# A change to a kernel

A Trainium2 kernel in raw Bass. Each change is traced through the code before it is run; then its result is given, and at the end why.

## The inputs

From the reference program:

~~~python
kernel_name = 'mk_adaln_ffn_d4_seqx_r4_2518c5'
~~~

The reference program's inputs, by name, type and shape:

~~~text
x: float32 [4, 512, 512]
fside_BxSxS_0: float32 [4, 512, 512]
cond_512: float32 [4, 128]
L0_cond_w: float32 [512]
L0_cond_u: float32 [512]
L0_ffn_w1: float32 [2048, 512]
L0_ffn_b1: float32 [2048]
L0_ffn_ln_g: float32 [2048]
L0_ffn_ln_b: float32 [2048]
L0_ffn_w2: float32 [512, 2048]
L0_ffn_b2: float32 [512]
L1_cond_w: float32 [512]
L1_cond_u: float32 [512]
L1_ffn_w_up: float32 [1024, 512]
L1_ffn_w_down: float32 [512, 1024]
L2_cond_w: float32 [512]
L2_cond_u: float32 [512]
L2_ffn_W_gate: float32 [8, 512]
L2_ffn_w_gate_proj: float32 [8, 512, 256]
L2_ffn_w_up_proj: float32 [8, 512, 256]
L2_ffn_w_down_proj: float32 [8, 256, 512]
L3_cond_w: float32 [512]
L3_cond_u: float32 [512]
L3_ffn_SU_ug: float32 [512]
L3_ffn_SU_dp: float32 [2048]
L3_ffn_Wscale_ug: float32 [4096]
L3_ffn_Wscale_dp: float32 [512]
L3_ffn_W_up: float32 [2048, 512]
L3_ffn_W_gate: float32 [2048, 512]
L3_ffn_W_down: float32 [512, 2048]
~~~

## The kernel

This version passes the check below. Parts that the changes do not touch are left out, as marked.

~~~python
from contextlib import ExitStack
import concourse.bass as bass
from concourse import mybir
F32 = mybir.dt.float32
F32R = mybir.dt.float32r
BF16 = mybir.dt.bfloat16
U32 = mybir.dt.uint32
ALU = mybir.AluOpType
ACT = mybir.ActivationFunctionType
AXIS = mybir.AxisListType
ds = bass.ds
P = 128
LAYERS = 4
BATCH, TIME, CH = 4, 512, 512
TOK = BATCH * TIME
CT = CH // P
TILES = TOK // P
TPB = TIME // P
# ... lines 19 to 22 left out
NCHUNK = 8
# ... lines 24 to 30 left out
BACK = 3
# ... lines 32 to 36 left out
def pipeline(eng, schedule, n, unroll=2, back=BACK, peel=0):
    schedule = [entry if len(entry) == 3 else entry + (1,) for entry in schedule]
    deepest = max(lag for _, lag, _ in schedule)
    back *= max(every for _, _, every in schedule)
    lead = -(-max(deepest + back, peel) // unroll) * unroll
    bodies = (n - lead) // unroll
    def step(j, base, u, peeled):
        for op, lag, every in schedule:
            if (u - lag) % every or peeled and not 0 <= j - lag < n:
                continue
            if every == 1:
                op(j - lag, (u - lag) % unroll)
            else:
                number = (u - lag) // every
                op(base(every) + number, number % (unroll // every))
    for j in range(lead):
        step(j, lambda every: 0, j, True)
    if bodies > 0:
        with eng.Fori(0, bodies) as r:
            for u in range(unroll):
                step(r * unroll + (lead + u), lambda every: r * (unroll // every) + lead // every, u, False)
    for j in range(lead + max(bodies, 0) * unroll, n + deepest):
        step(j, lambda every: 0, j, True)
# ... lines 60 to 82 left out
def wait(eng, event, i):
    if isinstance(i, int) and i < 0:
        return
    eng.wait_ge(event.sem, event.after(i))
def wait_dma(eng, slots, i, slot):
    if isinstance(i, int) and i < 0:
        return
    eng.wait_ge(slots[slot].sem, slots[slot].after(i - slot * slots[slot].per // len(slots)))
def up_to_last(i):
    return min(i, TILES - 1) if isinstance(i, int) else i
def done(instruction, event):
    instruction.then_inc(event.sem, event.step)
# ... lines 95 to 97 left out
def setup_tables(core, c, d):
    nc = core.nc
    E = core.event
    with ExitStack() as s:
# ... lines 102 to 133 left out
        def _(eng):
# ... lines 135 to 141 left out
            done(eng.tensor_scalar(half_tf[:, :], tf[:, :], 0.5, 0.5, ALU.mult, ALU.add), vec)
            done(eng.tensor_scalar(neg_gain4[:, :], tf[:, :], -0.2, -0.8, ALU.mult, ALU.add), vec)
# ... lines 144 to 165 left out
class DownTransform:
# ... lines 167 to 172 left out
    def E(self, name):
        return self.e.setdefault(name, self.core.event(f"{self.name}_{name}"))
    def on(self, eng, stage):
        return lambda i, slot: stage(eng, i, slot % 2)
    def load(self, eng, i, p):
        wait(eng, self.E("lo"), i - 2)
        done(eng.dma_start(self.a[p][:, :], self.src(i)), self.loaded[p])
    def high(self, eng, i, p):
        wait_dma(eng, self.loaded, i, p)
        wait(eng, self.E("product"), i - 2)
        wait(eng, self.E("lo"), i - 2)
        done(eng.activation(self.hi[p][:, :], self.a[p][:, :], ACT.Copy), self.E("hi"))
    def low(self, eng, i, p):
        wait(eng, self.E("hi"), i)
        wait(eng, self.E("product"), i - 2)
        done(eng.tensor_tensor(self.lo[p][:, :], self.a[p][:, :], self.hi[p][:, :].bitcast(F32), ALU.subtract),
             self.E("lo"))
# ... lines 190 to 207 left out
class Ternary:
# ... lines 209 to 212 left out
    def load(self, eng, i):
        wait(eng, self.signed, i - 2)
        done(eng.dma_start(self.raw[i % 2], self.parts[i][0]), self.loaded[i % 2])
    def round(self, eng, i):
# ... lines 217 to 219 left out
        done(eng.tensor_scalar(raw, raw, inv[:, column:column + 1], ROUND, ALU.mult, ALU.add), self.rounded)
# ... lines 221 to 224 left out
    def two_per_step(self, eng, stage):
        def op(i, slot):
            if isinstance(i, int) and 2 * i < len(self.parts):
                stage(eng, 2 * i)
                stage(eng, 2 * i + 1)
        return op
class Wkv:
    def __init__(self, core, scope, c, fside, out, layer, slots, gate=None, preloads=()):
# ... lines 233 to 239 left out
        buf = lambda n: [core.sb(scope, f"wkv{layer}_{n}{p}", [P, TIME], F32) for p in range(slots)]
        self.k, self.ek, self.eu, self.ekv = buf("k"), buf("ek"), buf("eu"), buf("ekv")
        self.fd, self.bd, self.fn, self.bn = buf("fd"), buf("bd"), buf("fn"), buf("bn")
    def E(self, name):
        return self.e.setdefault(name, self.core.event(f"wkv_{name}"))
    def on(self, eng, stage):
        return lambda i, slot: stage(eng, i, slot % self.slots)
    def load(self, eng, i, p):
        wait(eng, self.E("num"), i - self.slots)
        done(eng.dma_start(self.k[p][:, :], self.fside[:, ds(i * TIME, TIME)]), self.k_in[p])
    def cap(self, eng, i, p):
# ... lines 251 to 255 left out
        done(eng.tensor_scalar(self.eu[p][:, :], self.k[p][:, :], self.u[:, ds(i, 1)], 30.0, ALU.add, ALU.min),
             self.E("capped"))
    def exps(self, eng, i, p):
        if "exps" in self.preloads:
# ... lines 260 to 262 left out
        done(eng.activation(self.eu[p][:, :], self.eu[p][:, :], ACT.Exp), self.E("exps"))
    def products(self, eng, i, p):
        wait(eng, self.E("exps"), i)
        wait(eng, self.E("newton"), i - self.slots)
        done(eng.tensor_tensor(self.ekv[p][:, :], self.ek[p][:, :], self.k[p][:, :], ALU.mult), self.E("ekv"))
        done(eng.tensor_tensor(self.eu[p][:, :], self.eu[p][:, :], self.ek[p][:, :], ALU.subtract), self.E("extra"))
        wait(eng, self.E("extra"), i)
        wait(eng, self.E("ekv"), i)
        done(eng.tensor_tensor(self.k[p][:, :], self.eu[p][:, :], self.k[p][:, :], ALU.mult), self.E("extra_v"))
    def scans(self, eng, i, values, forward, backward):
        decay = self.decay[:, ds(i, 1)].to_broadcast([P, TIME])
        eng.tensor_tensor_scan(forward[:, :], decay, values[:, :], 0.0, op0=ALU.mult, op1=ALU.add)
        return eng.tensor_tensor_scan(backward[:, ::-1], decay, values[:, ::-1], 0.0, op0=ALU.mult, op1=ALU.add)
    def scan_d(self, eng, i, p):
        wait(eng, self.E("exps"), i)
        wait(eng, self.E("ratio"), i - self.slots)
        done(self.scans(eng, i, self.ek[p], self.fd[p], self.bd[p]), self.E("scan_d"))
    def scan_n(self, eng, i, p):
        wait(eng, self.E("ekv"), i)
        wait(eng, self.E("num"), i - self.slots)
        wait_dma(eng, self.sent, i - self.slots, p)
        done(self.scans(eng, i, self.ekv[p], self.fn[p], self.bn[p]), self.E("scan_n"))
    def den(self, eng, i, p):
        fd = self.fd[p][:, :]
        wait(eng, self.E("scan_d"), i)
        done(eng.tensor_tensor(fd, fd, self.bd[p][:, :], ALU.add), self.E("both"))
        wait(eng, self.E("both"), i)
        wait(eng, self.E("extra"), i)
        done(eng.tensor_tensor(fd, fd, self.eu[p][:, :], ALU.add), self.E("den"))
        wait(eng, self.E("den"), i)
        done(eng.tensor_scalar(fd, fd, 1e-8, None, ALU.max), self.E("den_max"))
    def num(self, eng, i, p):
        fn = self.fn[p][:, :]
        wait(eng, self.E("scan_n"), i)
        done(eng.tensor_tensor(fn, fn, self.bn[p][:, :], ALU.add), self.E("both_n"))
        wait(eng, self.E("both_n"), i)
        wait(eng, self.E("extra_v"), i)
        done(eng.tensor_tensor(fn, fn, self.k[p][:, :], ALU.add), self.E("num"))
# ... lines 301 to 308 left out
        done(eng.activation(r0, r0, ACT.Exp, scale=-1.0), self.E("recip"))
    def divide(self, eng, i, p):
# ... lines 311 to 313 left out
        done(eng.tensor_tensor(bd, self.fd[p][:, :], r0, ALU.mult), self.E("residual"))
        wait(eng, self.E("residual"), i)
        done(eng.scalar_tensor_tensor(bd, bd, 2.0, r0, ALU.subtract, ALU.mult), self.E("newton"))
        wait(eng, self.E("newton"), i)
        wait(eng, self.E("num"), i)
        done(eng.scalar_tensor_tensor(fn, fn, self.neg_gain[:, ds(i, 1)], bd, ALU.mult, ALU.mult), self.E("ratio"))
    def gated(self, eng, i, p):
        fn = self.fn[p][:, :]
        wait(eng, self.E("ratio"), i)
        done(eng.tensor_tensor(fn, self.gate[:, ds(i * TIME, TIME)], fn, ALU.mult), self.E("gated"))
    def store(self, eng, i, p):
        wait(eng, self.E("ratio") if self.gate is None else self.E("gated"), i)
        done(eng.dma_start(self.out[:, ds(i * TIME, TIME)], self.fn[p][:, :]), self.sent[p])
# ... lines 327 to 332 left out
def front(core, c, d, z_out, down_mid):
# ... lines 334 to 337 left out
    E = lambda n: e.setdefault(n, core.event(f"front_{n}"))
    x_in, gate_done = core.event("x_loaded", 16), core.event("gate_done")
    raw_in = [core.event(f"front_raw{p}", 32, 2) for p in range(2)]
    with ExitStack() as s:
# ... lines 342 to 354 left out
        block = s.enter_context(nc.Block())
        @block.sync
        def _(eng):
            def load_raw(i, slot):
                p = slot % 2
                wait(eng, E("abs_sum"), i - 2)
                eng.dma_start(raw[p][:, 0:2 * W12].rearrange("p (w n) -> p w n", w=2),
                              d["w12"][:, :, ds(i * W12, W12)]).then_inc(raw_in[p].sem, 16)
                eng.dma_start(raw[p][:, 2 * W12:].rearrange("p (w n) -> p w n", w=2),
                              d["wud"][:, :, ds(i * WUD, WUD)]).then_inc(raw_in[p].sem, 16)
            def load_x(i, slot):
                if isinstance(i, int) and i == 0:
                    done(eng.dma_start(c["x"][:, :, :].rearrange("p k t -> p (k t)"), d["x"]), x_in)
            pipeline(eng, [(w.on(eng, w.load), 0), (load_x, 0), (dt.on(eng, dt.load), 0), (load_raw, 0),
                           (dt.on(eng, dt.store), 1), (w.on(eng, w.store), 3)], UNITS, SLOTS, SLOTS)
            for k in range(NP):
                tern.load(eng, k)
            w.stored(eng)
            dt.all_stored(eng)
        @block.tensor
        def _(eng):
            def abs_sum(i, slot):
                wait(eng, E("abs"), i)
                n = 2 * W12 + 2 * WUD
                for k in range(0, n, 512):
                    last = eng.matmul(p_sum[:, k:k + 512], c["ones"][:, :], raw[slot % 2][:, k:k + 512],
                                      start=isinstance(i, int) and i == 0, stop=isinstance(i, int) and i == UNITS - 1)
                done(last, E("abs_sum"))
            pipeline(eng, [(abs_sum, 1), (dt.on(eng, dt.product), 1)], UNITS, SLOTS, SLOTS)
        @block.scalar
        def _(eng):
            def gates(i, slot):
                if isinstance(i, int) and i == 1:
                    wait(eng, x_in, 0)
                    for k in range(CT):
                        done(eng.activation(gate[:, k * TOK:(k + 1) * TOK], c["x"][:, k, :], ACT.Sigmoid), gate_done)
                    eng.preload_act_table_set(EXP_LN_TABLES)
            def absolute(i, slot):
# ... lines 393 to 399 stand in the diff
        @block.gpsimd
        def _(eng):
            def gated(i, slot):
                wait(eng, gate_done, CT - 1)
                w.gated(eng, i, slot)
            pipeline(eng, [(gated, 3), (w.on(eng, w.products), 0), (w.on(eng, w.num), 1)], UNITS, SLOTS, SLOTS)
        @block.vector
        def _(eng):
            pipeline(eng, [(w.on(eng, w.cap), 0), (w.on(eng, w.scan_n), 1), (dt.on(eng, dt.low), 1),
                           (w.on(eng, w.scan_d), 0), (w.on(eng, w.den), 1), (w.on(eng, w.divide), 2)],
                     UNITS, SLOTS, SLOTS)
            wait(eng, E("abs_sum"), UNITS - 1)
            at = 0
            for k, width in enumerate((W12, W12, WUD, WUD)):
                done(eng.tensor_reduce(sums[:, k:k + 1], p_sum[:, at:at + width], AXIS.X, ALU.add), E("sums"))
                at += width
            wait(eng, E("sums"), 3)
            for k, total in ((0, P * CT * FF0), (2, P * CT * FF1)):
                done(eng.tensor_scalar(c["wscales"][:, k:k + 2], sums[:, k:k + 2], 1.0 / total, EPS, ALU.mult, ALU.max),
                     E("scales"))
            wait(eng, E("scales"), 1)
            done(eng.reciprocal(c["wscale_inv"][:, :], c["wscales"][:, :]), E("inverse"))
            wait(eng, E("inverse"), 0)
            for k in range(NP):
                tern.round(eng, k)
    w.finish()
    dt.finish()
def layer0(core, c, d, z_in, w, tern):
    nc = core.nc
    e = {}
    def E(name):
        return e.setdefault(name, core.event(f"row_{name}"))
    FT = FF0 // P
    PEEL = len(tern.parts) // 2
    W2_PARTS = 8
    z_loaded = core.dma_event("row_z")
    rows_in = core.event("l0_rows", 16)
    with ExitStack() as s:
# ... lines 438 to 457 left out
        def _(eng):
            for k in rows:
                done(eng.dma_start(rows[k][:, :], d[f"l0_{k}"].to_broadcast([P, rows[k].shape[1]])), rows_in)
            def load(i, p):
# ... lines 462 to 464 left out
            pipeline(eng, [(tern.two_per_step(eng, tern.load), 0), (load, 0), (w.on(eng, w.load), 0),
# ... lines 466 to 468 left out
        def _(eng):
# ... lines 470 to 500 left out
            def down(i, p):
# ... lines 502 to 508 left out
                done(last, E("down"))
# ... lines 510 to 515 left out
            pipeline(eng, [(rows_of_z, 0), (cols_of_q1, 0), (up, 0), (down, 3), (cols_of_q2, 2), (cols_of_y, 3)], TILES)
        @block.scalar
        def _(eng):
# ... lines 519 to 527 left out
            def silu(i, p):
                wait(eng, E("a"), i)
                done(eng.activation(a[p][:, :], a[p][:, :], ACT.Silu), E("silu"))
            def gelu(i, p):
                wait(eng, E("silu"), i)
# ... lines 533 to 547 left out
            def q2_cols(i, p):
                wait(eng, E("cols_of_q2"), i)
                wait(eng, E("down"), i - 2)
# ... lines 551 to 553 left out
            pipeline(eng, [(tern.two_per_step(eng, tern.sign), 0), (squares1, 0), (squares3, 2), (q2_cols, 3), (q1_cols, 0),
                           (w.on(eng, w.exps), 0), (silu, 0), (gelu, 0), (squares2, 0), (w.on(eng, w.recip), 0)], TILES, peel=PEEL)
        @block.gpsimd
        def _(eng):
# ... lines 558 to 569 left out
            def shift(i, p):
                wait(eng, E("gain"), i)
                done(eng.tensor_tensor(n[p][:, :], n[p][:, :], rows["b"][:, :], ALU.add), E("n"))
            wait(eng, rows_in, 3)
            pipeline(eng, [(rsqrt1, 0), (gain, 1), (rsqrt3, 2), (w.on(eng, w.products), 0), (shift, 1),
                           (w.on(eng, w.num), 0), (rsqrt2, 0)], TILES)
        @block.vector
        def _(eng):
            def mean_square(out, ss, width, i, p, ready, name, last_use):
                wait(eng, E(ready), i)
                wait(eng, E(last_use), i - 2)
                done(eng.tensor_scalar(out[p][:, :], ss[p][:, :], 1.0 / width, EPS, ALU.mult, ALU.add), E(name + "_v"))
# ... lines 582 to 600 left out
            def quant1(i, p):
# ... lines 602 to 604 left out
                done(eng.tensor_scalar(qm1[p][:, :], p_z[:, :], c1[p][:, :], ROUND, ALU.mult, ALU.add), E("qm1"))
            def biased(i, p):
# ... lines 607 to 609 left out
                done(eng.scalar_tensor_tensor(a[p][:, :], p_a[:, :], dq1[p][:, :], rows["b1"][:, :], ALU.mult, ALU.add),
# ... lines 611 to 616 left out
            def centred(i, p):
                wait(eng, E("rstd"), i)
                wait(eng, E("cols_of_q2"), i - 2)
                done(eng.tensor_scalar(n[p][:, :], a[p][:, :], mean[p][:, :], rstd[p][:, :], ALU.add, ALU.mult), E("t"))
# ... lines 621 to 625 left out
            def quant2(i, p):
# ... lines 627 to 629 left out
                done(eng.tensor_scalar(n[p][:, :], n[p][:, :], c3[p][:, :], ROUND, ALU.mult, ALU.add), E("qm2"))
            def q2_cols(i, p):
                wait(eng, E("cols_of_q2"), i)
                wait(eng, E("down"), i - 2)
                done(eng.tensor_scalar(qt2[p][:, FF0 // 2:], p_a[:, FF0 // 2:], -ROUND, None, ALU.add), E("qt2b"))
            def y_out(i, p):
                wait(eng, E("down"), i)
                wait(eng, E("cols_of_y"), i - 2)
                done(eng.scalar_tensor_tensor(y[p][:, :], p_y[:, :], dq3[p][:, :], rows["b2"][:, :], ALU.mult, ALU.add),
                     E("y"))
            def residual(i, p):
                wait(eng, E("cols_of_y"), i)
                done(eng.tensor_tensor(x_tile(i), x_tile(i), t3(p_x[:, :]), ALU.add), E("x"))
            wait(eng, rows_in, 3)
            pipeline(eng, [(tern.two_per_step(eng, tern.round), 0), (centred, 1), (max1, 0), (quant1, 0),
                           (w.on(eng, w.cap), 0), (max3, 2), (w.on(eng, w.divide), 1), (biased, 0),
                           (w.on(eng, w.scan_d), 0), (w.on(eng, w.scan_n), 0), (quant2, 2), (w.on(eng, w.den), 0),
                           (y_out, 3), (negative_mean, 0), (q2_cols, 2), (residual, 3), (deviation, 0)],
# ... lines 648 to 651 left out
def layer1(core, c, d, ratio, w, down_mid, down_full):
    nc = core.nc
    e = {}
    def E(name):
        return e.setdefault(name, core.event(f"row_{name}"))
    OT = FF1 // P
    r_in = core.dma_event("row_ratio")
    with ExitStack() as s:
# ... lines 660 to 687 left out
        def _(eng):
            done(eng.dma_start(h16_raw[:, :], d["had_tiles"]), h16_in)
            def load(i, p):
                wait(eng, E("z"), i - 2)
                done(eng.dma_start(t3(rt[p][:, :]), ratio.rearrange("p (k t) -> p k t", k=CT)[:, :, ds(i * P, P)]),
                     r_in[p])
            pipeline(eng, [(load, 0), (w.on(eng, w.load), 0), (dt.on(eng, dt.load), 0), (dt.on(eng, dt.store), 3),
# ... lines 695 to 698 left out
        def _(eng):
# ... lines 700 to 745 left out
            def down(i, p):
# ... lines 747 to 751 left out
                done(last, E("down"))
# ... lines 753 to 759 left out
            pipeline(eng, [(cols_of_q2, 3), (hadamard_z, 1), (hadamard_h0, 2), (cols_of_q1, 1), (hadamard_h1, 2),
                           (up, 1), (down, 3), (cols_of_y, 4), (dt.on(eng, dt.product), 1)], TILES)
        @block.scalar
        def _(eng):
# ... lines 764 to 790 left out
            def y_out(i, p):
                wait(eng, E("down"), i)
# ... lines 793 to 797 left out
            pipeline(eng, [(y_out, 4), (dt.on(eng, dt.evacuate), 2), (dt.on(eng, dt.high), 0), (w.on(eng, w.recip), 1),
                           (round1, 1), (q1_cols, 1), (w.on(eng, w.exps), 0), (gate_row, 0), (round2, 2), (relu_h, 1),
                           (split_z, 0)], TILES)
        @block.gpsimd
        def _(eng):
# ... lines 803 to 811 left out
            pipeline(eng, [(square, 2), (w.on(eng, w.num), 1), (w.on(eng, w.products), 0), (gated, 0)], TILES)
        @block.vector
        def _(eng):
# ... lines 815 to 842 left out
            def low_h(i, p):
# ... lines 844 to 853 left out
            def q2_cols(i, p):
                wait(eng, E("cols_of_q2"), i)
                wait(eng, E("down"), i - 2)
                done(eng.tensor_scalar(qt2[p][:, :], p_u[:, :], -ROUND, None, ALU.add), E("qt2"))
            def residual(i, p):
                wait(eng, E("cols_of_y"), i)
                done(eng.tensor_tensor(x_tile(i), x_tile(i), t3(p_x[:, :]), ALU.add), E("x"))
# ... lines 861 to 863 left out
            pipeline(eng, [(low_h, 2), (quant1, 1), (q2_cols, 3), (residual, 5), (w.on(eng, w.cap), 0), (x_copy, 0),
                           (w.on(eng, w.divide), 1), (w.on(eng, w.scan_d), 0), (quant2, 2), (w.on(eng, w.scan_n), 0),
                           (dt.on(eng, dt.low), 0), (w.on(eng, w.den), 0), (low_z, 0)], TILES)
# ... lines 867 to 871 left out
class Chain:
    def __init__(self, core, name, length):
        self.event, self.length, self.n = core.event(name), length, 0
    def __call__(self, eng, instruction, i):
        k = self.n % self.length
        self.n += 1
        instruction.then_inc(self.event.sem, 1)
        eng.wait_ge(self.event.sem, i * self.length + (self.event.base + k + 1))
class LayerInput:
    def __init__(self, core, scope, c, d, layer, ratio, weights_t, banks):
        self.core, self.c, self.d, self.layer, self.ratio, self.weights_t = core, c, d, layer, ratio, weights_t
        self.zhi = core.sb(scope, f"zhi{layer}", [P, CT, TOK], F32R)
        self.zlo = core.sb(scope, f"zlo{layer}", [P, CT, TOK], F32R)
        self.g = core.pair(scope, f"in{layer}_g", [P, TIME], F32)
        self.banks = banks
        self.ratio_in = [core.event(f"in_ratio{b}", 16) for b in range(BATCH)]
        self.const_in = core.event(f"in{layer}_constants", 16)
        self.e = {}
        if layer == 2:
            self.wg = core.sb(scope, "rt_wg", [P, CT, EXPERTS], F32)
            self.wgh = core.sb(scope, "rt_wgh", [P, CT, EXPERTS], F32R)
            self.wgl = core.sb(scope, "rt_wgl", [P, CT, EXPERTS], F32R)
            self.index = core.sb(scope, "rt_index", [P, EXPERTS], F32)
            self.logit_t = core.sb(scope, "rt_logit_t", [EXPERTS, TIME], F32)
            self.weight_t = core.sb(scope, "rt_weight_t", [EXPERTS, TIME], F32)
            small = lambda n, w, dt=F32: core.sb(scope, f"rt_{n}", [P, TPB, w], dt)
            self.top, self.top_i, self.top_f, self.score = (small("top", 8), small("top_i", 8, U32),
                                                            small("top_f", 8), small("score", 8))
            self.first, self.second, self.pair2 = small("first", 8), small("second", 8), small("pair2", 2)
            self.mx, self.total, self.inv, self.sum2, self.inv2 = (small(n, 1) for n in
                                                                   ("mx", "total", "inv", "sum2", "inv2"))
            self.chain = Chain(core, "rt_chain", 20)
            self.sent = core.event("rt_weights_sent", 16)
        else:
            self.H = core.sb(scope, "in3_H", [P, 1, CT, CT, P], F32R)
            self.H_built, self.H_last = core.event("hadamard_built"), 6
            self.su = core.sb(scope, "in3_su", [P, CT], F32)
    def E(self, name):
# ... lines 910 to 915 stand in the diff
        return self.zlo[:, :, i * TIME:(i + 1) * TIME]
    def x(self, i):
        return self.c["x"][:, :, i * TIME:(i + 1) * TIME]
    def loads(self, eng):
        if self.layer == 2:
            done(eng.dma_start(self.wg[:, :, :], self.d["router"].rearrange("p (k e) -> p k e", k=CT)), self.const_in)
# ... lines 922 to 933 stand in the diff
        for n in range(i * CT, (i + 1) * CT):
            if n + 1 < BATCH * CT:
                gate(n + 1)
            wait(eng, self.E("z"), n)
            done(eng.activation(self.high(i)[:, n % CT, :], self.g[n % 2][:, :], ACT.Copy), self.E("z_high"))
    def logits_out(self, eng, i):
        wait(eng, self.E("logits"), i)
        wait(eng, self.E("rows"), i - 1)
        done(eng.activation(self.logit_t[:, :], self.banks[0:EXPERTS, 0, :], ACT.Copy), self.E("logit_t"))
    def exp(self, eng, i):
        wait(eng, self.E("shifted"), i)
        done(eng.activation(self.score[:, :, :], self.score[:, :, :], ACT.Exp), self.E("exp"))
    def weights_out(self, eng, i):
        wait(eng, self.E("cols"), i)
        wait(eng, self.sent, i - 1)
        done(eng.activation(self.weight_t[:, :], self.banks[0:EXPERTS, 2, :], ACT.Copy), self.E("weight_t"))
    def round_transformed(self, eng, i):
        wait(eng, self.E("fwht"), i)
        done(eng.activation(self.high(i), self.banks[:, :, :], ACT.Copy), self.E("high"))
    def send(self, eng, i):
        wait(eng, self.E("weight_t"), i)
        done(eng.dma_start(self.weights_t.rearrange("(e f) t -> e f t", f=BATCH)[:, i, :], self.weight_t[:, :]), self.sent)
    def logits(self, eng, i):
        wait(eng, self.E("wgl"), 0)
        wait(eng, self.E("z_low"), CT * i + CT - 1)
        wait(eng, self.E("logit_t"), i - 1)
        n = 0
        for k in range(CT):
            for w, z in ((self.wgh, self.high(i)), (self.wgh, self.low(i)), (self.wgl, self.high(i))):
                last = eng.matmul(self.banks[0:EXPERTS, 0, :], w[:, k, :], z[:, k, :],
                                  start=(n == 0), stop=(n == 3 * CT - 1))
                n += 1
        done(last, self.E("logits"))
        wait(eng, self.E("logit_t"), i)
        wait(eng, self.E("shifted"), i - 1)
        for t in range(TPB):
            last = eng.transpose(self.banks[:, 1, 8 * t:8 * t + 8], self.logit_t[:, t * P:(t + 1) * P],
                                 self.c["ident"][0:EXPERTS, 0:EXPERTS])
        done(last, self.E("rows"))
    def cols(self, eng, i):
        wait(eng, self.E("routed"), i)
        wait(eng, self.E("weight_t"), i - 1)
        for t in range(TPB):
            last = eng.transpose(self.banks[0:EXPERTS, 2, t * P:(t + 1) * P], self.score[:, t, :],
                                 self.c["ident"][:, :])
        done(last, self.E("cols"))
    def fwht(self, eng, i):
        wait(eng, self.H_built, self.H_last)
        wait(eng, self.E("z_low"), CT * i + CT - 1)
        wait(eng, self.E("low"), i - 1)
        for j in range(CT):
            for k in range(CT):
                for t, part in enumerate((self.high(i), self.low(i))):
                    last = eng.matmul(self.banks[:, j, :], self.H[:, 0, k, j, :], part[:, k, :],
                                      start=(k + t == 0), stop=(k == CT - 1 and t == 1))
        done(last, self.E("fwht"))
    def constants(self, eng):
        if self.layer == 2:
            wait(eng, self.const_in, 1)
            done(eng.tensor_copy(self.wgh[:, :, :], self.wg[:, :, :]), self.E("wgh"))
            wait(eng, self.E("wgh"), 0)
            done(eng.tensor_tensor(self.wgl[:, :, :], self.wg[:, :, :], self.wgh[:, :, :].bitcast(F32), ALU.subtract),
                 self.E("wgl"))
        else:
            wait(eng, self.const_in, 0)
            hadamard_blocks(self.core, eng, self.H, self.c["H128"], 1)
    def z(self, eng, i):
# ... lines 1001 to 1015 stand in the diff
        wait(eng, self.E("high"), i)
        done(eng.tensor_tensor(self.low(i), self.banks[:, :, :], self.high(i).bitcast(F32), ALU.subtract), self.E("low"))
    def route(self, eng, i):
        link = lambda ins: self.chain(eng, ins, i)
        score, top, top_i, first, second = self.score, self.top, self.top_i, self.first, self.second
        l3 = self.banks[:, 1, 0:TPB * 8].rearrange("p (t e) -> p t e", e=EXPERTS)
        wide8 = lambda ap: ap.to_broadcast([P, TPB, EXPERTS])
        wait(eng, self.E("rows"), i)
        wait(eng, self.E("cols"), i - 1)
        link(eng.tensor_reduce(self.mx[:, :, 0], l3, AXIS.X, ALU.max))
        done(eng.tensor_tensor(score[:, :, :], l3, wide8(self.mx[:, :, :]), ALU.subtract), self.E("shifted"))
        wait(eng, self.E("exp"), i)
        link(eng.tensor_reduce(self.total[:, :, 0], score[:, :, :], AXIS.X, ALU.add))
        link(eng.reciprocal(self.inv[:, :, :], self.total[:, :, :]))
        link(eng.tensor_tensor(score[:, :, :], score[:, :, :], wide8(self.inv[:, :, :]), ALU.mult))
        for t in range(TPB):
            link(eng.max(top[:, t, :], score[:, t, :]))
        for t in range(TPB):
            link(eng.max_index(top_i[:, t, :], top[:, t, :], score[:, t, :]))
        link(eng.tensor_copy(self.top_f[:, :, :], top_i[:, :, :]))
        link(eng.tensor_tensor(self.sum2[:, :, :], top[:, :, 0:1], top[:, :, 1:2], ALU.add))
        link(eng.reciprocal(self.inv2[:, :, :], self.sum2[:, :, :]))
        link(eng.tensor_tensor(self.pair2[:, :, :], top[:, :, 0:2], self.inv2[:, :, :].to_broadcast([P, TPB, 2]),
                               ALU.mult))
        idx = self.index[:, :].rearrange("p (o e) -> p o e", o=1).to_broadcast([P, TPB, EXPERTS])
        link(eng.tensor_tensor(first[:, :, :], idx, wide8(self.top_f[:, :, 0:1]), ALU.is_equal))
        link(eng.tensor_tensor(second[:, :, :], idx, wide8(self.top_f[:, :, 1:2]), ALU.is_equal))
        link(eng.tensor_tensor(first[:, :, :], first[:, :, :], wide8(self.pair2[:, :, 0:1]), ALU.mult))
        link(eng.tensor_tensor(second[:, :, :], second[:, :, :], wide8(self.pair2[:, :, 1:2]), ALU.mult))
        done(eng.tensor_tensor(score[:, :, :], first[:, :, :], second[:, :, :], ALU.add), self.E("routed"))
    def z_ready(self, eng, batch):
        if self.layer == 2:
            wait(eng, self.E("z_low"), CT * batch + CT - 1)
        else:
            wait(eng, self.E("low"), batch)
    def banks_free(self, eng):
        if self.layer == 2:
            wait(eng, self.E("weight_t"), BATCH - 1)
        else:
            wait(eng, self.E("low"), BATCH - 1)
    def finish(self):
        advance(self.ratio_in, 1)
        if self.layer == 3:
            advance([self.H_built], self.H_last + 1)
def gated_ffn(core, c, d, layer, ratio, weights_t):
    nc = core.nc
    e = {}
    def E(name, step=1, per=1):
        return e.setdefault(name, core.event(f"ffn_{name}", step, per))
    N, U = NCHUNK * BATCH, 2 * BATCH
# ... lines 1066 to 1069 left out
    with ExitStack() as s:
# ... lines 1071 to 1073 left out
        hf = core.pair(s, f"ffn{layer}_h", [P, TIME], F32)
        hh = [core.pair(s, f"ffn{layer}_hh{t}_", [P, TIME], F32R) for t in range(HT)]
        hl = [core.pair(s, f"ffn{layer}_hl{t}_", [P, TIME], F32R) for t in range(HT)]
        if layer == 2:
            rows = core.pair(s, "ffn2_rows", [P, TIME], F32)
# ... lines 1079 to 1081 left out
            gate_s = core.sb(s, "ffn3_gate_scale", [P, NCHUNK, BATCH], F32)
            up_s = core.sb(s, "ffn3_up_scale", [P, NCHUNK, BATCH], F32)
            gate_c = core.pair(s, "ffn3_gate_chunk", [P, HT], F32)
            out_s = core.sb(s, "ffn3_out_scale", [P, CT], F32)
        p_g = [core.banks(s, f"ffn{layer}_pg{t}", [P, TIME]) for t in range(HT)]
        p_u = [core.banks(s, f"ffn{layer}_pu{t}", [P, TIME]) for t in range(HT)]
        p_o = core.banks(s, f"ffn{layer}_po", [P, CT, TIME])
        inp = LayerInput(core, s, c, d, layer, ratio, weights_t, p_o)
        w = Wkv(core, s, c, d["fside"], c["ratio3"], 3, 1, preloads=("exps", "recip")) if layer == 2 else None
        block = s.enter_context(nc.Block())
        def chunk_w(parts, slot, which, k, o):
            at = {"gate": k * CHUNK, "up": GU + k * CHUNK, "down": 2 * GU + k * CH}[which] + o * P
            return parts[slot // BATCH][:, at:at + P]
        @block.sync
        def _(eng):
            inp.loads(eng)
            if layer == 3:
                done(eng.dma_start(ws[:, :, :, :].rearrange("p a b t -> p (a b t)"), d["wscale_ug"]), consts)
                done(eng.dma_start(su[:, :, :].rearrange("p b t -> p (b t)"), d["su_dp"]), consts)
                done(eng.dma_start(out_s[:, :], d["wscale_dp"]), consts)
            def load_row(i, slot):
                if isinstance(i, int) and i < BATCH:
                    wait(eng, inp.sent, i)
                wait(eng, E("h1"), i - 2)
                done(eng.dma_start(rows[slot % 2][:, :], weights_t[ds(i, 1), :].to_broadcast([P, TIME])),
                     row_in[slot % 2])
            def load(i, slot):
                if slot % BATCH:
                    return
                wait(eng, w_hi, i - BATCH)
                wait(eng, w_lo, i - BATCH)
                if layer == 2:
                    done(eng.dma_start(raw[:, :], d["moe"][ds(i * (P // BATCH), P), :]), w_in)
                else:
                    done(eng.dma_start(raw[:, 0:2 * GU], d["gated"][ds(i * (P // BATCH), P), :]), w_in)
                    done(eng.dma_start(raw[:, 2 * GU:].rearrange("p (h n) -> p h n", h=HT),
                                       d["down3"][ds(i * (CHUNK // BATCH), CHUNK), :]
                                       .rearrange("(h p) n -> p h n", p=P)), w2_in[slot // BATCH])
            extra = []
# ... lines 1121 to 1127 stand in the diff
        def _(eng):
            def high(i, slot):
                if slot % BATCH:
                    return
                wait(eng, w_in, i)
                if layer == 3:
                    wait_dma(eng, w2_in, i, slot // BATCH)
                wait(eng, E("down"), i - U + BATCH - 1)
                done(eng.activation(wh[slot // BATCH][:, :], raw[:, :], ACT.Copy), w_hi)
            def silu(i, slot):
                for t in range(HT):
                    wait(eng, E(f"gate{t}"), i)
                    wait(eng, E(f"hh{t}"), i - 1)
                    wait(eng, E(f"hl{t}"), i - 1)
                    scale = 1.0
                    if layer == 3:
                        if slot % BATCH == 0:
                            wait(eng, E("chunk_scale", BATCH, BATCH), i)
                        scale = gate_c[slot // BATCH][:, t:t + 1]
                    done(eng.activation(hf[t][:, :], p_g[t][:, :], ACT.Silu, scale=scale), E(f"silu{t}"))
                for t in range(HT):
                    wait(eng, E(f"h{t}"), i)
# ... lines 1150 to 1159 stand in the diff
                               (inp.on(eng, inp.round_transformed), 2), (silu, BATCH)], N, U)
        @block.gpsimd
        def _(eng):
            def low(i, slot):
                if slot % BATCH:
                    return
                wait(eng, w_hi, i)
                done(eng.tensor_tensor(wl[slot // BATCH][:, :], raw[:, :], wh[slot // BATCH][:, :].bitcast(F32),
                                       ALU.subtract), w_lo)
            def low_h(i, slot):
                for t in range(HT):
                    wait(eng, E(f"hh{t}"), i)
# ... lines 1172 to 1178 stand in the diff
        def _(eng):
            def gate_up(i, slot):
                tok = slice(slot % BATCH * TIME, (slot % BATCH + 1) * TIME)
                wait(eng, w_lo, i - slot % BATCH)
                if isinstance(i, int) and i < BATCH:
                    inp.z_ready(eng, i)
                for t in range(HT):
                    for which, ps, free, ev in (("gate", p_g[t], f"silu{t}", f"gate{t}"), ("up", p_u[t], f"h{t}", f"up{t}")):
                        wait(eng, E(free), i - 1)
                        n = 0
                        for k in range(CT):
                            for part, z in ((wh, inp.zhi), (wh, inp.zlo), (wl, inp.zhi)):
                                last = eng.matmul(ps[:, :], chunk_w(part, slot, which, k, t), z[:, k, tok],
                                                  start=(n == 0), stop=(n == 3 * CT - 1))
                                n += 1
                        done(last, E(ev))
            def down(i, slot):
                for t in range(HT):
                    wait(eng, E(f"hl{t}"), i)
                wait(eng, E("x"), i - 1)
                if isinstance(i, int) and i == 0:
                    inp.banks_free(eng)
                for o in range(CT):
                    n = 0
                    for k in range(HT):
                        for w, h in ((wh, hh), (wh, hl), (wl, hh)):
                            last = eng.matmul(p_o[:, o, :], chunk_w(w, slot, "down", k, o), h[k][slot % 2][:, :],
# ... lines 1206 to 1213 stand in the diff
            if layer == 3:
                wait(eng, consts, 2)
                link = Chain(core, "ffn_scales_chain", 1)
                eng.tensor_scalar(gate_s[:, :, 0:HT], ws[:, 1, :, :], CH ** -0.5, None, ALU.mult)
                eng.tensor_scalar(out_s[:, :], out_s[:, :], FF3 ** -0.5, None, ALU.mult)
                link(eng, eng.tensor_tensor(up_s[:, :, 0:HT], ws[:, 0, :, :], su[:, :, :], ALU.mult), 0)
                done(eng.tensor_scalar(up_s[:, :, 0:HT], up_s[:, :, 0:HT], CH ** -0.5, None, ALU.mult), E("scales"))
                wait(eng, E("scales"), 0)
            def hidden(i, slot):
                tb = slot % BATCH
                if layer == 2:
                    wait_dma(eng, row_in, i, slot % 2)
                elif tb == 0:
                    wait(eng, E("silu1"), i - U + BATCH - 1)
                    done(eng.tensor_copy(gate_c[slot // BATCH][:, :], gate_s[:, :, :].rearrange("p b t -> p (b t)")[:, ds(i, HT)]),
                         E("chunk_scale", BATCH, BATCH))
                for t in range(HT):
                    wait(eng, E(f"up{t}"), i)
                    wait(eng, E(f"silu{t}"), i)
                    wait(eng, E(f"hl{t}"), i - 1)
                    wait(eng, E(f"hh{t}"), i - 1)
                    if layer == 2:
                        done(eng.tensor_tensor(hf[t][:, :], p_u[t][:, :], hf[t][:, :], ALU.mult), E(f"gu{t}"))
                        wait(eng, E(f"gu{t}"), i)
                        done(eng.tensor_tensor(hf[t][:, :], hf[t][:, :],
                                               rows[slot % 2][:, :], ALU.mult), E(f"h{t}"))
                    else:
                        scale = up_s[:, :, :].rearrange("p b t -> p (b t)")[:, ds(i - tb + t, 1)]
                        done(eng.scalar_tensor_tensor(hf[t][:, :], p_u[t][:, :], scale, hf[t][:, :],
                                                      ALU.mult, ALU.mult), E(f"h{t}"))
            def add(i, slot):
                tb = slot % BATCH
# ... lines 1246 to 1251 stand in the diff
                    for o in range(CT):
                        last = eng.scalar_tensor_tensor(x[:, o, :], p_o[:, o, :], out_s[:, o:o + 1], x[:, o, :],
                                                        ALU.mult, ALU.add)
                done(last, E("x"))
            if w:
                pipeline(eng, [(inp.on(eng, inp.z), 1), (inp.on(eng, inp.route), 2), (hidden, BATCH), (add, BATCH + 1),
                               (w.on(eng, w.cap), 2, 2), (w.on(eng, w.scan_d), 2, 2), (w.on(eng, w.scan_n), 3, 2),
                               (w.on(eng, w.den), 3, 2), (w.on(eng, w.divide), 3, 2)], N, U)
            else:
                pipeline(eng, [(inp.on(eng, inp.z), 1), (inp.on(eng, inp.low_transformed), 2), (hidden, BATCH),
                               (add, BATCH + 1)], N, U)
    for name, ev in e.items():
        if name not in ("scales", "gu0", "gu1") or layer == 2 and name != "scales":
            ev.base += ev.step * (NCHUNK if ev.step > 1 else N)
    inp.finish()
    if layer == 2:
        advance(row_in, N // 2)
        w.finish()
    else:
        advance(w2_in, NCHUNK // 2)
def build(nc, d, out):
    ctx = ExitStack()
    with ctx:
        core = Core(nc, ctx)
        ratio = nc.dram_tensor("ratio", [P, LAYERS * CT * TOK], F32).ap()
        down_mid, down_full = (nc.dram_tensor(n, [FF3, CH], F32).ap() for n in ("down3_mid", "down3_full"))
        weights_t = nc.dram_tensor("router_weights", [EXPERTS * BATCH, TIME], F32).ap()
        d = dict(d, down3=down_full)
        sb = lambda n, shape, dt=F32: core.sb(ctx, n, shape, dt)
        c = {
            "ident": sb("ident", [P, P]), "ones": sb("ones", [P, P]),
            "neg_round": sb("neg_round", [P, 1]), "pos_round": sb("pos_round", [P, 1]),
            "minus_half": sb("minus_half", [P, 1]),
            "u16": sb("u16", [P, LAYERS * CT]), "u64": sb("u64", [P, LAYERS * CT, BATCH]),
            "decay": sb("decay", [P, LAYERS * CT, BATCH]), "neg_gain": sb("neg_gain", [P, LAYERS * CT, BATCH]),
            "wscales": sb("wscales", [P, 4]), "wscale_inv": sb("wscale_inv", [P, 4]),
            "H128": sb("H128", [P, P], F32R),
            "x": sb("x", [P, CT, TOK]),
# ... lines 1290 to 1292 left out
        def of_layer(layer):
            return ratio[:, layer * CT * TOK:(layer + 1) * CT * TOK]
# ... lines 1295 to 1313 left out
        for layer in (2, 3):
# ... lines 1315 to 1321 left out
def kernel(**inputs):
# ... lines 1323 to 1370 left out
    return got.reshape(P, CT, TOK).transpose(2, 1, 0).reshape(BATCH, TIME, CH)
~~~

## The check

Each version is built for the chip and then run in the instruction-level simulator with its race detector on. The run must end, and the outputs must be finite and agree with the reference within bounds. A version can fail by a data race, a semaphore race, a deadlock, NaN or inf, wrong values, a read of memory that it has not written, or a refusal by the build. The simulator fills memory that was never written with NaN and refuses most reads of bytes that still belong to an earlier tile. The race detector takes semaphore waits and drains, with what follows from them, as order. Queue order serves between TensorE's matmuls and transposes, except in the row-tile case below; on another engine it does not order a compute instruction's write after an earlier compute instruction's read, whatever the distance. It also counts as data races, when nothing orders them, two engines on one PSUM bank and 32-partition quadrant, reads included; two matmuls from different row tiles of one tiling mode into one bank and quadrant; and two Pool instructions in which different Q7 cores both read or both write the same 16 partitions, the cores being counted from each operand's start partition. A wait on an engine's compute instruction covers its earlier compute instructions. Most reads of SBUF or PSUM bytes last written under another tensor's name are refused, padding included.

## Change 1, to the kernel above

~~~diff
--- before.py
+++ after.py
@@ -393,7 +393,7 @@
                 raw_p, ready = raw[slot % 2][:, :], raw_in[slot % 2]
                 wait(eng, ready, i - slot % 2)
                 done(eng.activation(raw_p, raw_p, ACT.Abs), E("abs"))
-            pipeline(eng, [(absolute, 0), (w.on(eng, w.exps), 0), (dt.on(eng, dt.high), 0), (gates, 0),
+            pipeline(eng, [(w.on(eng, w.exps), 0), (absolute, 0), (dt.on(eng, dt.high), 0), (gates, 0),
                            (dt.on(eng, dt.evacuate), 1), (w.on(eng, w.recip), 1)], UNITS, SLOTS, SLOTS)
             for k in range(NP):
                 tern.sign(eng, k)
@@ -910,6 +910,9 @@
         return self.e.setdefault(name, self.core.event(f"in{self.layer}_{name}"))
     def on(self, eng, stage):
         return lambda i, slot: stage(eng, i) if isinstance(i, int) and i < BATCH else None
+    def early_and_last(self, stage):
+        return (lambda eng, i: stage(eng, i) if i < BATCH - 1 else None,
+                lambda eng, i: stage(eng, i) if i == BATCH - 1 else None)
     def high(self, i):
         return self.zhi[:, :, i * TIME:(i + 1) * TIME]
     def low(self, i):
@@ -922,12 +925,19 @@
             done(eng.dma_start(self.index[:, :], self.d["index"].to_broadcast([P, EXPERTS])), self.const_in)
         else:
             done(eng.dma_start(self.su[:, :], self.d["su_ug"]), self.const_in)
-        for i in range(BATCH):
-            done(eng.dma_start(self.high(i).bitcast(F32), self.ratio.rearrange("p (k t) -> p k t", k=CT)[:, :, i * TIME:(i + 1) * TIME]),
-                 self.ratio_in[i])
+    def load_ratio(self, eng, i):
+        ratio = self.ratio.rearrange("p (k t) -> p k t", k=CT)
+        done(eng.dma_start(self.high(i).bitcast(F32), ratio[:, :, i * TIME:(i + 1) * TIME]), self.ratio_in[i])
+    def residual(self, eng, i):
+        for n in range(i * CT, (i + 1) * CT):
+            x = self.x(i)[:, n % CT, :]
+            wait(eng, self.E("z"), n)
+            done(eng.tensor_tensor(x, x, self.g[n % 2][:, :], ALU.add), self.E("x"))
     def gate_and_round(self, eng, i):
         def gate(n):
             wait(eng, self.E("z_low"), n - 2)
+            if self.layer == 2:
+                wait(eng, self.E("x"), n - 2)
             done(eng.activation(self.g[n % 2][:, :], self.x(n // CT)[:, n % CT, :], ACT.Sigmoid), self.E("gate"))
         if i == 0:
             gate(0)
@@ -1001,15 +1011,13 @@
         wait(eng, self.ratio_in[i], 0)
         for n in range(i * CT, (i + 1) * CT):
             k, g = n % CT, self.g[n % 2][:, :]
-            ratio, low, x = self.high(i)[:, k, :].bitcast(F32), self.low(i)[:, k, :], self.x(i)[:, k, :]
+            ratio, low = self.high(i)[:, k, :].bitcast(F32), self.low(i)[:, k, :]
             wait(eng, self.E("gate"), n)
             if self.layer == 2:
                 done(eng.tensor_tensor(g, g, ratio, ALU.mult), self.E("z"))
-                wait(eng, self.E("z"), n)
-                done(eng.tensor_tensor(x, x, g, ALU.add), self.E("x"))
             else:
                 done(eng.scalar_tensor_tensor(g, g, self.su[:, k:k + 1], ratio, ALU.mult, ALU.mult), self.E("z"))
-                wait(eng, self.E("z"), n)
+            wait(eng, self.E("z"), n)
             wait(eng, self.E("z_high"), n)
             done(eng.tensor_tensor(low, g, ratio, ALU.subtract), self.E("z_low"))
     def low_transformed(self, eng, i):
@@ -1121,7 +1129,7 @@
             if w:
                 extra = [(inp.on(eng, inp.send), 3), (load_row, BATCH), (w.on(eng, w.store), 4, 2),
                          (w.on(eng, w.load), 1, 2)]
-            pipeline(eng, [(load, 0)] + extra, N, U)
+            pipeline(eng, [(inp.on(eng, inp.load_ratio), 0), (load, 0)] + extra, N, U)
             if w:
                 w.stored(eng)
         @block.scalar
@@ -1150,10 +1158,11 @@
                     wait(eng, E("down"), i - 2)
                     wait(eng, E(f"hl{t}"), i - 2)
                     done(eng.activation(hh[t][slot % 2][:, :], hf[t][:, :], ACT.Copy), E(f"hh{t}"))
+            first, last = inp.early_and_last(inp.weights_out)
             if w:
-                pipeline(eng, [(inp.on(eng, inp.gate_and_round), 1), (high, 1),
+                pipeline(eng, [(inp.on(eng, inp.gate_and_round), 1), (high, 1), (inp.on(eng, first), 3),
                                (inp.on(eng, inp.logits_out), 2), (inp.on(eng, inp.exp), 2),
-                               (silu, BATCH), (inp.on(eng, inp.weights_out), 2),
+                               (silu, BATCH), (inp.on(eng, last), 2),
                                (w.on(eng, w.exps), 2, 2), (w.on(eng, w.recip), 3, 2)], N, U)
             else:
                 pipeline(eng, [(inp.on(eng, inp.gate_and_round), 1), (high, 1),
@@ -1172,7 +1181,7 @@
                     done(eng.tensor_tensor(hl[t][slot % 2][:, :], hf[t][:, :], hh[t][slot % 2][:, :].bitcast(F32),
                                            ALU.subtract), E(f"hl{t}"))
             if w:
-                pipeline(eng, [(low, 1), (w.on(eng, w.products), 2, 2), (low_h, BATCH), (w.on(eng, w.num), 3, 2)], N, U)
+                pipeline(eng, [(inp.on(eng, inp.residual), 1), (low, 1), (w.on(eng, w.products), 2, 2), (low_h, BATCH), (w.on(eng, w.num), 3, 2)], N, U)
             else:
                 pipeline(eng, [(low, 1), (low_h, BATCH)], N, U)
         @block.tensor
@@ -1206,8 +1215,12 @@
                                               start=(n == 0), stop=(n == 3 * HT - 1))
                             n += 1
                 done(last, E("down"))
-            pipeline(eng, [(inp.on(eng, inp.logits if layer == 2 else inp.fwht), 2), (gate_up, BATCH)]
-                     + ([(inp.on(eng, inp.cols), 2)] if layer == 2 else []) + [(down, BATCH + 1)], N, U)
+            first, last = inp.early_and_last(inp.cols)
+            if layer == 2:
+                pipeline(eng, [(inp.on(eng, inp.logits), 2), (inp.on(eng, first), 3), (gate_up, BATCH),
+                               (inp.on(eng, last), 2), (down, BATCH + 1)], N, U)
+            else:
+                pipeline(eng, [(inp.on(eng, inp.fwht), 2), (gate_up, BATCH), (down, BATCH + 1)], N, U)
         @block.vector
         def _(eng):
             inp.constants(eng)
@@ -1246,6 +1259,8 @@
                 x = c["x"][:, :, tb * TIME:(tb + 1) * TIME]
                 wait(eng, E("down"), i)
                 wait(eng, E("x"), i - 1)
+                if layer == 2 and isinstance(i, int) and i < BATCH:
+                    wait(eng, inp.E("x"), CT * i + CT - 1)
                 if layer == 2:
                     last = eng.tensor_tensor(x, x, p_o[:, :, :], ALU.add)
                 else:
~~~

### Trace

**Step 1. Hunks in order.**
- Front, scalar: `w.exps` now precedes `absolute`. Buffers `eu`, `ek`, `raw`; events `exps`, `abs`.
- `early_and_last`: splits a stage into i = 0..2 and i = 3.
- `loads` loses the ratio DMAs, which move to `load_ratio` (`zhi`, `ratio_in[i]`).
- New `residual`: `x += g`, event in2 `x`. `gate` gains a wait on `x` n-2 in layer 2.
- `z` loses the x update; the `z` wait becomes common to both layers.
- Sync pipeline: `load_ratio` at lag 0.
- Scalar, layer 2: `weights_out` for i < 3 at lag 3, placed before `logits_out`; i = 3 stays at lag 2 after `silu`.
- Pool: `residual` at lag 1, first in the schedule.
- Tensor: `cols` for i < 3 at lag 3, after `logits` and before `gate_up`; i = 3 at lag 2 after `gate_up`.
- Vector `add`: waits for in2 `x` in layer 2.

**Step 2. Front reorder.** Can `exps(i)` ahead of `absolute(i)` close a cycle? The visible chain is `exps(i)` on vector `cap(i)`, on sync `w.load(i)`. That load follows `load_raw(i-1)`, which waits `abs_sum` i-3. `abs_sum(i-3)` needs `absolute(i-3)`, issued three scalar steps earlier. On the vector queue, `cap(i)` follows `divide(i-3)`, `den(i-2)` and `scan_d(i-1)`, which need only earlier scalar steps. No cycle arises in the printed lines. Part of `exps` and `cap` is left out.

**Step 3. `load_ratio`.** With `pipeline` peeling, layer 3 has lead = ceil((0+3)/8)*8 = 8, so i = 0..3 are Python ints and `on` calls the stage. `z(i)` waits `self.ratio_in[i]`, each event receiving one 16 increment. At step 0 `load_ratio(0)` has no wait, and those for batches 1..3 follow the weight loads on sync. `load(i)` acts at slots 0 and 4; at step 0 its waits have index -4 and are skipped. At step 4 `load(4)` needs `w_hi` and `w_lo` of index 0, after all four ratio DMAs have been issued. That ordering is sound.

**Step 4. `residual` and `g`.** The Pool operation reads and writes SBUF only: `x`, `g`, all F32 from partition 0, so it is legal. Is `g[n%2]` overwritten too early? `gate(n)` waits `z_low` n-2 (the vector read, itself after `z_high` n-2) and `x` n-2 (the Pool read). All three readers are covered. Is `x` written before the sigmoid reads it? `residual` waits `z` n, and `z` n waited `gate` n. Closed.

**Step 5. `x` against `add`.** `add(i)` for i < 4 writes batch i after `wait(eng, inp.E("x"), CT * i + CT - 1)`: values for n = 3, 7, 11, 15, exactly the last chunk of each batch. Later trips on the vector engine follow through these waits. In layer 3 neither the stage nor the wait exists. The name is `in2_x`, separate from `ffn_x`.

**Step 6. Moved `cols` and `weights_out`: the first trips.** Layer 2 runs step j, each engine in its schedule order.

Step 2: tensor runs `logits(0)`: matmuls, increment `logits`, wait `logit_t` 0, transposes, increment `rows`. `cols` at lag 3 has i = -1 and is skipped. Scalar runs `gate_and_round(1)`, `high(1)`, then skips `weights_out` and runs `logits_out(0)`: wait `logits` 0, write `logit_t`. Next `exp(0)` waits `shifted` 0, which the vector's `route(0)` gives after `rows` 0. Step 2 completes, and `routed` 0 arrives.

Step 3, tensor: the order is `logits(1)`, then `cols(0)`. Inside `logits(1)`, after the matmuls and `done(last, self.E("logits"))`, stands `wait(eng, self.E("logit_t"), i)` with i = 1. The queue stops there until `logit_t` has its second increment.

Step 3, scalar: the order is `gate_and_round(2)`, `high(2)`, `weights_out(0)`, then `logits_out(1)`. `weights_out(0)` begins `wait(eng, self.E("cols"), i)` with i = 0.

**Step 7. Does anything release either side?** `cols` is incremented only in `cols`, by `done(last, self.E("cols"))`. Its call for i = 0 stands behind `logits(1)` on the tensor queue. `logit_t` is incremented only by `logits_out`. Its second call is behind `weights_out(0)` on the scalar queue. So:
- tensor holds at `logit_t` 1, needing scalar `logits_out(1)`;
- scalar holds at `cols` 0, needing tensor `cols(0)`.

Could the engines reorder around the wait? The Trainium skill's PSUM page states that ScalarE's queue is strict FIFO, and that TensorE's matmuls start and complete in program order; its only reordering pulls weight loads ahead. Neither permits a transpose to pass a semaphore wait or the activation to pass its predecessor.

**Step 8. Is step 3 really reached, with integer indices?** The scalar's deepest lag is 4 and back = 3 * 2 = 6, so lead = 16. Tensor's deepest is 5, plus 3, giving lead 8. Both peel step 3 and pass i = 0 and i = 1 as ints. `first` accepts 0 because 0 < `BATCH - 1` = 3. `wait` skips only negative indices. The hold is certain on every schedule.

**Step 9. The old order.** It had `cols(0)` after `logits(0)` within step 2, and `weights_out(0)` after `exp(0)` in step 2, so no such crossing existed. The split keeps this order only for i = 3.

**Step 10. Remaining places.** `score` is guarded by `route`'s `cols` i-1 wait; bank 2 by `cols`'s `weight_t` i-1 wait. `send(i)` at sync step i+3 and `load_row(i)` at i+4 would follow. None of these matters once both queues are held.

**Step 11. Weighing.** No race or unwritten read appeared in the printed changed lines. The crossed waits in layer 2 at step 3, `logit_t` 1 against `cols` 0, are certain and depend on no timing. The forecast is a deadlock.

Verdict before the run: it deadlocks (chance of passing: 3 in 100).

### Result

The version deadlocked.

~~~text
DeadlockException: Deadlock detected!
simulate(): machine quiescent with 7 timeline(s) still parked — deadlock:
  Core 0: ACT waits for PE, PE waits for ACT.
  The program has branches, so an instruction said to be still to come may never run.
  Core 0: ACT is stuck at I-6972 (Activation, kernel.py:959): row_mk2 (Sem236) is 16 and must be >= 17. PE I-7959 (Matmult, kernel.py:987) would add 1, but comes 8 instructions after I-7950, where PE is stuck; 3 more instructions would add to it.
  Core 0: PE is stuck at I-7950 (EventSemaphore, just before kernel.py:980): down_first_loaded0 (Sem118) is 129 and must be >= 130. ACT I-6975 (Activation, kernel.py:952) would add 1, but comes 2 instructions after I-6972, where ACT is stuck; 2 more instructions would add to it.
  Core 0: SP is stuck at I-6630 (DMACopy, kernel.py:965): down_second_stored0 (Sem214) is 128 and must be >= 129. ACT I-6972 (Activation, kernel.py:959) would add 1, but ACT is stuck at it; 3 more instructions would add to it.
  Core 0: PL is stuck at I-7622 (TensorTensor, kernel.py:297): wkv_scan_n (Sem137) is 48 and must be >= 49. DVE I-9513 (TensorScalarPtr, kernel.py:275) would add 1, but comes 24 instructions after I-9467, where DVE is stuck; 11 more instructions would add to it.
  Core 0: DVE is stuck at I-9467 (EventSemaphore, just before kernel.py:1033): down_first_loaded1 (Sem119) is 129 and must be >= 130. PE I-7954 (Matmult, kernel.py:980) would add 1, but comes 4 instructions after I-7950, where PE is stuck; 2 more instructions would add to it.
~~~

## Trying a fix

Steps 6 and 7 found it: `row_mk2` 16 of 17 is `cols` 0, wanted by ACT at `weights_out(0)`; `down_first_loaded0` 129 of 130 is `logit_t` 1, wanted by PE inside `logits(1)`. The early `cols` must precede the next `logits`, matching the scalar's order.

~~~diff
--- before.py
+++ after.py
@@ -1218,5 +1218,5 @@
             first, last = inp.early_and_last(inp.cols)
             if layer == 2:
-                pipeline(eng, [(inp.on(eng, inp.logits), 2), (inp.on(eng, first), 3), (gate_up, BATCH),
+                pipeline(eng, [(inp.on(eng, first), 3), (inp.on(eng, inp.logits), 2), (gate_up, BATCH),
                                (inp.on(eng, last), 2), (down, BATCH + 1)], N, U)
             else:
~~~

At step 3, `cols(0)` needs only `routed` 0 from step 2, so it releases `weights_out(0)`, then `logits_out(1)` and `logits(1)`. At step 5, `cols(2)` precedes `logits(3)`, and `cols(3)` still follows `gate_up(1)` and precedes `down(0)`. Banks and `score` keep their waits. The remaining risk is a race or stall that the deadlock hid, chiefly in `residual` on Pool or in left-out lines; the printed waits show none. Chance of passing: 88 in 100.

The patched version passed the check.

The run confirms the cure in the simulator: the crossed waits are gone and no later fault shows; it was not run on a chip. On the tensor queue the patch takes the move back: `logits(0)`, `cols(0)`, `logits(1)`, `cols(1)`, `logits(2)`, `gate_up(0)`, `cols(2)`, `logits(3)`, `gate_up(1)`, `cols(3)`, `down(0)` is also the order before change 1. The later place of `weights_out` on the scalar queue and the other hunks stay. "must precede the next `logits`" is too strong: by the printed waits, `logits_out` before `first` on scalar would also release both queues. No hunk was tested alone.

## Why change 1 failed

An instruction that stands behind an unmet wait on its own queue cannot release that wait; this follows from the code and the run. Before the change, `cols(i)` and `weights_out(i)` both ran in the step of `logits(i)`, ahead of the next batch's exchange on either queue. On a chip the change would hang too (not run): ScalarE's queue is strict FIFO, and TensorE's only reordering pulls weight loads ahead.

The trace in hindsight. Steps 6 and 7 decided the forecast, and step 8 makes the hold certain: both engines peel step 3. Step 9 holds as well, since `first` takes only 0 to 2.

Step 2 left part of `exps` and `cap` open. The patched version keeps the front reorder, the `load_ratio` move and the Pool `residual`, and passes, which settles those doubts for the simulator.

To carry over. When stages that wait on each other across engines are reordered, write the order of each queue and follow every wait, those in the middle of a stage included (here the wait for `logit_t` i inside `logits`), to the instruction that releases it. That instruction may stand behind another wait, as `logits_out(1)` stands behind the wait of `weights_out(0)` in the patched version, but not behind one that, directly or through other queues, can be met only after the first wait is met.
